# Naming of the feed-forward and router weights, the router's on-chip tensors and semaphores, and the attention denominator in a raw Bass attention plus mixture-of-experts kernel

A Trainium2 kernel in raw Bass, reviewed for correctness before it was run.

## The reference

~~~python
import numpy as np
import jax
import jax.numpy as jnp
def _softmax(x, axis=-1):
    return jax.nn.softmax(x, axis=axis)
def _gelu(x):
    return jax.nn.gelu(x, approximate=True)
def _silu(x):
    return jax.nn.silu(x)
def _sigmoid(x):
    return jax.nn.sigmoid(x)
def _layernorm(x, axis=-1, eps=1e-05):
    m = jnp.mean(x, axis=axis, keepdims=True)
    v = jnp.var(x, axis=axis, keepdims=True)
    return (x - m) / jnp.sqrt(v + eps)
def _scatter_add(tgt, idx, src, axis=0):
    return tgt.at[idx].add(src)
def _segment_sum(src, seg, n):
    return jax.ops.segment_sum(src, seg, n)
kernel_name = 'mk_adaln_ffn_d1_seqx_r8_d5fad7'
def setup_inputs(seed: int=0):
    np.random.seed(seed)
    _w = jnp.asarray
    def _rec_inputs():
        import jax
        import jax.numpy as jnp
        _rk = jax.random.key(seed)
        x = -0.0002928 + 1 * jax.random.normal(jax.random.fold_in(_rk, 1), (16, 128, 128), jnp.float32)
        _lenS = 128 - jax.random.randint(jax.random.fold_in(_rk, 7), (16,), 0, max(1, 128 // 4) + 1, jnp.int32)
        _lenS2 = 128 - jax.random.randint(jax.random.fold_in(_rk, 8), (16,), 0, max(1, 128 // 4) + 1, jnp.int32)
        cond_64 = -0.0184271 + 1.00439 * jax.random.normal(jax.random.fold_in(_rk, 12), (16, 64), jnp.float32)
        _validS = jnp.arange(128)[None, :] < _lenS[:, None]
        _validS2 = jnp.arange(128)[None, :] < _lenS2[:, None]
        _causal = jnp.tril(jnp.ones((128, 128), dtype=bool))
        mask_BxS_bf1 = jnp.ones((16, 128), dtype=bool)
        return (x, cond_64, mask_BxS_bf1)
    x, cond_64, mask_BxS_bf1 = _rec_inputs()
    def _L0_cond_setup():
        import jax, jax.numpy as jnp
        import numpy as np
        DIM = 128
        HEADS = 16
        DIM_HEAD = 64
        SCALE = 8.0
        def ln(x, g, eps=1e-05):
            mean = x.mean(axis=-1, keepdims=True)
            var = ((x - mean) ** 2).mean(axis=-1, keepdims=True)
            return (x - mean) * jax.lax.rsqrt(var + eps) * g
        def l2norm(t):
            n = jnp.maximum(jnp.linalg.norm(t, axis=-1, keepdims=True), 1e-12)
            return t / n
        def rel_pos_bias(n, w0, b0, g0, w1, b1, g1, w2, b2, dtype):
            pos = jnp.arange(-n + 1, n, dtype=dtype)[:, None]
            h = jax.nn.silu(ln(pos @ w0 + b0, g0))
            h = jax.nn.silu(ln(h @ w1 + b1, g1))
            h = h @ w2 + b2
            i = jnp.arange(n)
            idx = i[:, None] - i[None, :] + n - 1
            bias = h[idx]
            return jnp.transpose(bias, (2, 0, 1))
        key = jax.random.key(seed)
        ks = jax.random.split(key, 16)
        b, n = (2, 256)
        inner = HEADS * DIM_HEAD
        s = 0.02
        return {'x': jax.random.normal(ks[0], (b, n, DIM), jnp.float32), 'mask': jnp.ones((b, n), dtype=bool), 'g_norm': jnp.ones((DIM,), jnp.float32), 'Wq': jax.random.normal(ks[1], (DIM, inner), jnp.float32) * s, 'Wkv': jax.random.normal(ks[2], (DIM, 2 * DIM_HEAD), jnp.float32) * s, 'q_scale': jnp.ones((DIM_HEAD,), jnp.float32), 'k_scale': jnp.ones((DIM_HEAD,), jnp.float32), 'null_kv': jax.random.normal(ks[3], (2, DIM_HEAD), jnp.float32), 'null_attn_bias': jax.random.normal(ks[4], (HEADS,), jnp.float32), 'w0': jax.random.normal(ks[5], (1, DIM), jnp.float32) * s, 'b0': jnp.zeros((DIM,), jnp.float32), 'g0': jnp.ones((DIM,), jnp.float32), 'w1': jax.random.normal(ks[6], (DIM, DIM), jnp.float32) * s, 'b1': jnp.zeros((DIM,), jnp.float32), 'g1': jnp.ones((DIM,), jnp.float32), 'w2': jax.random.normal(ks[7], (DIM, HEADS), jnp.float32) * s, 'b2': jnp.zeros((HEADS,), jnp.float32), 'Wout': jax.random.normal(ks[8], (inner, DIM), jnp.float32) * s, 'g_out': jnp.ones((DIM,), jnp.float32)}
    _L0_cond_all = _L0_cond_setup()
    _L0_cond_in = {k: v for k, v in _L0_cond_all.items() if k in ('g_norm', 'Wq', 'Wkv', 'q_scale', 'k_scale', 'null_attn_bias', 'w0', 'b0', 'g0', 'w1', 'b1', 'g1', 'w2', 'b2', 'Wout', 'g_out')}
    del _L0_cond_all
    def _L0_ffn_setup():
        import jax, jax.numpy as jnp
        import numpy as np
        H, I, E_ROUTED, TOP_K = (128, 352, 7, 2)
        B, S = (4, 256)
        def _expert(h, g, u, d):
            return jnp.einsum('...i,hi->...h', jax.nn.silu(h @ g.T) * (h @ u.T), d)
        key = jax.random.key(seed)
        ks = jax.random.split(key, 10)
        sc = 0.02
        return {'x': jax.random.normal(ks[0], (B, S, H), dtype=jnp.float32), 'sg': jax.random.normal(ks[1], (I, H), dtype=jnp.float32) * sc, 'su': jax.random.normal(ks[2], (I, H), dtype=jnp.float32) * sc, 'sd': jax.random.normal(ks[3], (H, I), dtype=jnp.float32) * sc, 'rg': jax.random.normal(ks[4], (E_ROUTED, I, H), dtype=jnp.float32) * sc, 'ru': jax.random.normal(ks[5], (E_ROUTED, I, H), dtype=jnp.float32) * sc, 'rd': jax.random.normal(ks[6], (E_ROUTED, H, I), dtype=jnp.float32) * sc, 'wr': jax.random.normal(ks[7], (E_ROUTED, H), dtype=jnp.float32) * sc, 'rb': jnp.zeros((E_ROUTED,), dtype=jnp.float32)}
    _L0_ffn_all = _L0_ffn_setup()
    _L0_ffn_in = {k: v for k, v in _L0_ffn_all.items() if k in ('sg', 'su', 'sd', 'rg', 'ru', 'rd', 'wr', 'rb')}
    del _L0_ffn_all
    return {'x': x, 'cond_64': cond_64, 'mask_BxS_bf1': mask_BxS_bf1, 'L0_cond_g_norm': _L0_cond_in['g_norm'], 'L0_cond_Wq': _L0_cond_in['Wq'], 'L0_cond_Wkv': _L0_cond_in['Wkv'], 'L0_cond_q_scale': _L0_cond_in['q_scale'], 'L0_cond_k_scale': _L0_cond_in['k_scale'], 'L0_cond_null_attn_bias': _L0_cond_in['null_attn_bias'], 'L0_cond_w0': _L0_cond_in['w0'], 'L0_cond_b0': _L0_cond_in['b0'], 'L0_cond_g0': _L0_cond_in['g0'], 'L0_cond_w1': _L0_cond_in['w1'], 'L0_cond_b1': _L0_cond_in['b1'], 'L0_cond_g1': _L0_cond_in['g1'], 'L0_cond_w2': _L0_cond_in['w2'], 'L0_cond_b2': _L0_cond_in['b2'], 'L0_cond_Wout': _L0_cond_in['Wout'], 'L0_cond_g_out': _L0_cond_in['g_out'], 'L0_ffn_sg': _L0_ffn_in['sg'], 'L0_ffn_su': _L0_ffn_in['su'], 'L0_ffn_sd': _L0_ffn_in['sd'], 'L0_ffn_rg': _L0_ffn_in['rg'], 'L0_ffn_ru': _L0_ffn_in['ru'], 'L0_ffn_rd': _L0_ffn_in['rd'], 'L0_ffn_wr': _L0_ffn_in['wr'], 'L0_ffn_rb': _L0_ffn_in['rb']}
def reference(x, cond_64, mask_BxS_bf1, L0_cond_g_norm, L0_cond_Wq, L0_cond_Wkv, L0_cond_q_scale, L0_cond_k_scale, L0_cond_null_attn_bias, L0_cond_w0, L0_cond_b0, L0_cond_g0, L0_cond_w1, L0_cond_b1, L0_cond_g1, L0_cond_w2, L0_cond_b2, L0_cond_Wout, L0_cond_g_out, L0_ffn_sg, L0_ffn_su, L0_ffn_sd, L0_ffn_rg, L0_ffn_ru, L0_ffn_rd, L0_ffn_wr, L0_ffn_rb):
    import jax
    import jax.numpy as jnp
    def _L0_cond_ref(x, mask, g_norm, Wq, Wkv, q_scale, k_scale, null_kv, null_attn_bias, w0, b0, g0, w1, b1, g1, w2, b2, Wout, g_out):
        import jax, jax.numpy as jnp
        import numpy as np
        DIM = 128
        HEADS = 16
        DIM_HEAD = 64
        SCALE = 8.0
        def ln(x, g, eps=1e-05):
            mean = x.mean(axis=-1, keepdims=True)
            var = ((x - mean) ** 2).mean(axis=-1, keepdims=True)
            return (x - mean) * jax.lax.rsqrt(var + eps) * g
        def l2norm(t):
            n = jnp.maximum(jnp.linalg.norm(t, axis=-1, keepdims=True), 1e-12)
            return t / n
        def rel_pos_bias(n, w0, b0, g0, w1, b1, g1, w2, b2, dtype):
            pos = jnp.arange(-n + 1, n, dtype=dtype)[:, None]
            h = jax.nn.silu(ln(pos @ w0 + b0, g0))
            h = jax.nn.silu(ln(h @ w1 + b1, g1))
            h = h @ w2 + b2
            i = jnp.arange(n)
            idx = i[:, None] - i[None, :] + n - 1
            bias = h[idx]
            return jnp.transpose(bias, (2, 0, 1))
        b, n, _ = x.shape
        xn = ln(x, g_norm)
        q = (xn @ Wq).reshape(b, n, HEADS, DIM_HEAD).transpose(0, 2, 1, 3)
        kv = xn @ Wkv
        k, v = (kv[..., :DIM_HEAD], kv[..., DIM_HEAD:])
        nk = jnp.broadcast_to(null_kv[0], (b, 1, DIM_HEAD))
        nv = jnp.broadcast_to(null_kv[1], (b, 1, DIM_HEAD))
        k = jnp.concatenate([nk, k], axis=1)
        v = jnp.concatenate([nv, v], axis=1)
        q = l2norm(q) * q_scale
        k = l2norm(k) * k_scale
        sim = jnp.einsum('bhid,bjd->bhij', q, k) * SCALE
        bias = rel_pos_bias(n, w0, b0, g0, w1, b1, g1, w2, b2, q.dtype)
        null_bias = jnp.broadcast_to(null_attn_bias[:, None, None], (HEADS, n, 1))
        attn_bias = jnp.concatenate([null_bias, bias], axis=-1)
        sim = sim + attn_bias
        neg = -jnp.finfo(sim.dtype).max
        causal = jnp.triu(jnp.ones((n, n + 1), dtype=bool), k=2)
        sim = jnp.where(causal, neg, sim)
        m = jnp.pad(mask, ((0, 0), (1, 0)), constant_values=True)[:, None, None, :]
        sim = jnp.where(m, sim, neg)
        attn = jax.nn.softmax(sim, axis=-1)
        out = jnp.einsum('bhij,bjd->bhid', attn, v)
        out = out.transpose(0, 2, 1, 3).reshape(b, n, HEADS * DIM_HEAD)
        return ln(out @ Wout, g_out)
    def _L0_ffn_ref(x, sg, su, sd, rg, ru, rd, wr, rb):
        import jax, jax.numpy as jnp
        import numpy as np
        H, I, E_ROUTED, TOP_K = (128, 352, 7, 2)
        B, S = (4, 256)
        def _expert(h, g, u, d):
            return jnp.einsum('...i,hi->...h', jax.nn.silu(h @ g.T) * (h @ u.T), d)
        shared_out = _expert(x, sg, su, sd)
        logits = x @ wr.T + rb
        probs = jax.nn.softmax(logits, axis=-1)
        scores, idx = jax.lax.top_k(probs, TOP_K)
        scores = scores / scores.sum(axis=-1, keepdims=True)
        w = jnp.sum(scores[..., None] * jax.nn.one_hot(idx, E_ROUTED, dtype=x.dtype), axis=-2)
        out = shared_out
        for e in range(E_ROUTED):
            out = out + w[..., e:e + 1] * _expert(x, rg[e], ru[e], rd[e])
        return out
    x = x + _L0_ffn_ref(_L0_cond_ref(x, mask_BxS_bf1, L0_cond_g_norm, L0_cond_Wq, L0_cond_Wkv, L0_cond_q_scale, L0_cond_k_scale, cond_64, L0_cond_null_attn_bias, L0_cond_w0, L0_cond_b0, L0_cond_g0, L0_cond_w1, L0_cond_b1, L0_cond_g1, L0_cond_w2, L0_cond_b2, L0_cond_Wout, L0_cond_g_out), L0_ffn_sg, L0_ffn_su, L0_ffn_sd, L0_ffn_rg, L0_ffn_ru, L0_ffn_rd, L0_ffn_wr, L0_ffn_rb)
    return x
_drawn_inputs = setup_inputs
def setup_inputs(seed=0):
    import zlib
    import numpy as np
    out = dict(_drawn_inputs(seed))
    spreads = {'L0_cond_g_norm': (1.0, 0.6),
     'L0_cond_q_scale': (1.0, 0.6),
     'L0_cond_k_scale': (1.0, 0.6),
     'L0_cond_b0': (0.0, 0.8),
     'L0_cond_g0': (1.0, 0.6),
     'L0_cond_b1': (0.0, 0.8),
     'L0_cond_g1': (1.0, 0.6),
     'L0_cond_b2': (0.0, 0.8),
     'L0_cond_g_out': (1.0, 0.6),
     'L0_ffn_rb': (0.0, 0.8)}
    factors = {'cond_64': 5.284,
     'L0_cond_Wq': 4.954,
     'L0_cond_Wkv': 4.99,
     'L0_cond_null_attn_bias': 7.435,
     'L0_cond_w0': 8.0,
     'L0_cond_w1': 8.0,
     'L0_cond_w2': 8.0,
     'L0_cond_Wout': 4.501,
     'L0_ffn_sg': 5.387,
     'L0_ffn_su': 5.578,
     'L0_ffn_sd': 5.518,
     'L0_ffn_rg': 7.768,
     'L0_ffn_ru': 7.69,
     'L0_ffn_rd': 7.66,
     'L0_ffn_wr': 8.0}
    for name, (base, spread) in spreads.items():
        noise = np.random.default_rng([zlib.crc32(name.encode()), seed]).standard_normal(out[name].shape)
        drawn = base * np.exp(spread * noise) if base else spread * noise
        out[name] = jnp.asarray(drawn.astype(out[name].dtype))
    for name, factor in factors.items():
        out[name] = (out[name] * factor).astype(out[name].dtype)
    return out
~~~

## The kernel before

This version passed the check below.

Parts that the change does not touch are left out, as marked.

~~~python
from contextlib import ExitStack
import concourse.bass as bass
from concourse import mybir
ALU = mybir.AluOpType
ACT = mybir.ActivationFunctionType
AX_X = mybir.AxisListType.X
F32 = mybir.dt.float32
F32R = mybir.dt.float32r
I32 = mybir.dt.int32
U32 = mybir.dt.uint32
P = 128
NEG = -1e30
EPS = 1e-5
NORM_GUARD_SQ = 1e-24
RSQRT_MAGIC = float(0x5F3759DF)
def need(eng, sem, value):
    if not isinstance(value, int) or value > 0:
        eng.wait_ge(sem, value)
def adaln_ffn_kernel(nc: bass.Bass, x, cond, mask, g_norm, wq, wkv, q_scale, k_scale, null_bias, w0, b0, g0,
                     w1, b1, g1, w2, b2, wout, g_out, sg, su, sd, rg, ru, rd, wr, rb, out):
    NB, S, D = x.shape
    H = null_bias.shape[0]
    DH = cond.shape[1]
    HD = H * DH
    NE, I, _ = rg.shape
    assert S == P and D == P and 2 * DH == P
    SCALE = 8.0
    KEYS = S + 1
    VW = DH + 1
    HC = 4
    NCH = H // HC
    QT = HD // P
    HALF = QT // 2
    STAGES = 4
    PEEL = 4
    CHAIN = 11
    SMALL_DMAS, MLP_DMAS, EXPERT_DMAS = 4, 13, 5
    ICH = 3
    IC = -(-I // ICH)
    E = NE + 1
    ctx = ExitStack()
    with ctx:
        def sb(name, shape, dt=F32):
            return ctx.enter_context(nc.sbuf_tensor(name, shape, dt))
        def sem(name):
            return ctx.enter_context(nc.semaphore(name))
        def shared(tile, at, *shape, parts=P):
            n = 1
            for k in shape:
                n *= k
            dims = " ".join(f"d{k}" for k in range(len(shape)))
            return tile[0:parts, at:at + n].rearrange(f"p ({dims}) -> p {dims}", **{f"d{k}": v for k, v in enumerate(shape)})
        bank = [ctx.enter_context(nc.psum_tensor(f"bank{i}", [P, 512], F32)) for i in range(8)]
        bias_dram = nc.dram_tensor("bias_rows", (H, P, 2 * P), F32, kind="Internal").ap()
# ... lines 55 to 65 left out
        KB = sb("KB", [P, NB, 2, KEYS])
        V1 = sb("V1", [P, NB, VW])
        NV = sb("NV", [H, H, VW])
        bias = sb("bias", [P, H, KEYS])
        biasm_space = sb("biasm_space", [P, 2 * H * KEYS])
        biasm = shared(biasm_space, 0, 2, H, KEYS)
        kdup = shared(biasm_space, 0, NB + 1, 2, DH)
        madd = sb("madd", [P, NB, KEYS])
        b2r = sb("b2r", [P, H])
# ... lines 75 to 88 left out
        sq = sb("sq", [P, QT * P])
        mask_u8 = sq[:, 0:NB * S // 4].bitcast(mask.dtype).rearrange("p (b s) -> p b s", b=NB)
        hsel = sb("hsel", [P, QT, H])
        rn = sb("rn", [P, 2, H])
        rt = sb("rt", [P, 3, 32])
        p_space = sb("p_space", [P, 2 * H * KEYS])
        Pb = shared(p_space, 0, 2, H, KEYS)
        squares = shared(p_space, 0, NB, D)
        ksq = shared(p_space, H * KEYS, NB + 1, DH)
        mx = sb("mx", [P, 2, H])
        pT = sb("pT", [P, 2, HC * P])
        pnT = sb("pnT", [H, P])
        rden = sb("rden", [P, HC])
        o_space = sb("o_space", [P, 2 * HD])
        o_sb = shared(o_space, 0, 2, HD)
        draw = shared(o_space, 0, 2, ICH * IC)
        oT_space = sb("oT_space", [P, 2 * QT * P])
        oT = shared(oT_space, 0, 2, QT * P)
        graw = shared(oT_space, 0, 2, 2, ICH, D, parts=IC)
        y_sb = xn
        GH = sb("GH", [P, E, 2, I], F32R)
        GL = sb("GL", [P, E, 2, I], F32R)
        DT = sb("DT", [IC, E, ICH, D])
        YT = xnT
        yh = sb("yh", [P, 2, P], F32R)
        yl = sb("yl", [P, 2, P], F32R)
        act_sb = shared(biasm_space, 0, 2, I)
        h_sb = shared(biasm_space, 2 * I, 2, ICH * IC)
        hT = shared(biasm_space, 2 * I + 2 * ICH * IC, 2, ICH * P, parts=IC)
        W = sb("W", [P, NB, E])
        wr_sb = sb("wr_sb", [NE, D])
        wrT = sb("wrT", [P, NE + 1])
        rbr = sb("rbr", [P, NE])
        L = shared(o_space, 0, NB, NE + 1)
        top = shared(o_space, NB * (NE + 1), NB, 8)
        topi = sb("topi", [P, NB, 8], U32)
        rw = sb("rw", [P, 6, NB])
        iota7 = sb("iota7", [P, NE])
        oh = shared(o_space, 2 * NB * (NE + 1), 2, NB, NE)
        gor = sb("gor", [P, D])
        dma_x, dma_wq, dma_small, dma_mask, dma_mlp, dma_wo, dma_wr = (sem(n) for n in (
            "dma_x", "dma_wq", "dma_small", "dma_mask", "dma_mlp", "dma_wo", "dma_wr"))
        dma_expert = [sem(f"dma_expert{i}") for i in range(2)]
        bias_stored, bias_loaded, out_stored = sem("bias_stored"), sem("bias_loaded"), sem("out_stored")
        const_made, pool_step, dve_step, act_step, pe_step = (sem(n) for n in (
            "const_made", "pool_step", "dve_step", "act_step", "pe_step"))
        mask_made = sem("mask_made")
        expert_turned, expert_high, expert_low, expert_down = (sem(n) for n in (
            "expert_turned", "expert_high", "expert_low", "expert_down"))
        q_made, q_kept, q_squared, sumsq_made, rnorm_step, rnorm_made = (sem(n) for n in (
            "q_made", "q_kept", "q_squared", "sumsq_made", "rnorm_step", "rnorm_made"))
        biasm_made, scored, biased, maxed, shifted, exped = (sem(n) for n in (
            "biasm_made", "scored", "biased", "maxed", "shifted", "exped"))
        p_turned, p_kept, pn_turned, pn_kept, mixed, den_made, o_kept = (sem(n) for n in (
            "p_turned", "p_kept", "pn_turned", "pn_kept", "mixed", "den_made", "o_kept"))
        o_turned, oT_kept, y_made, y_kept = (sem(n) for n in ("o_turned", "oT_kept", "y_made", "y_kept"))
        yh_made, yl_made, gate_made, up_made, silu_made, h_made, h_turned, hT_kept, down_made, fin_made = (
            sem(n) for n in ("yh_made", "yl_made", "gate_made", "up_made", "silu_made", "h_made", "h_turned",
                             "hT_kept", "down_made", "fin_made"))
        (mlp_normed, mlp_active, mlp_turned, mlp_kept, mlp_made, hrev_made, w_scaled, x_centred, x_squared, x_normed,
         x_turned, xT_kept, kv_made, k_kept, k_squared, k_normed, k_turned, kT_kept, y_centred, y_squared, y_normed,
         y_turned, yT_kept, wr_turned, wr_kept, logits_made, gap_made, gap_exped) = (sem(n) for n in (
             "mlp_normed mlp_active mlp_turned mlp_kept mlp_made hrev_made w_scaled x_centred x_squared x_normed "
             "x_turned xT_kept kv_made k_kept k_squared k_normed k_turned kT_kept y_centred y_squared y_normed "
             "y_turned yT_kept wr_turned wr_kept logits_made gap_made gap_exped").split())
        block = ctx.enter_context(nc.Block())
        def spread(ap, n):
            return ap.unsqueeze(2).to_broadcast([ap.shape[0], ap.shape[1], n])
        def row(v, n=P):
            return bass.AP(v.tensor, v.offset, [[0, n], [1, v.shape[-1]]])
        def run_steps(eng, step):
            for t in range(PEEL):
                step(t, t % 2, lambda k, t=t: 0 <= t - k < NB)
            with eng.Fori(0, (NB - PEEL) // 2) as i:
                for p in range(2):
                    step(2 * i + (PEEL + p), p, lambda k: True)
            for t in range(NB, NB + STAGES):
                step(t, t % 2, lambda k, t=t: 0 <= t - k < NB)
        def load_expert(sp, e, p):
            full = (ICH - 1) * IC
            if isinstance(e, int) and e == 0:
                ups, down = (sg, su), sd
            else:
                ups = tuple(w[bass.ds(e - 1, 1), :, :].rearrange("a i d -> (a i) d") for w in (rg, ru))
                down = rd[bass.ds(e - 1, 1), :, :].rearrange("a h i -> (a h) i")
            for k, src in enumerate(ups):
                sp.dma_start(graw[:, p, k, 0:ICH - 1, :],
                             src[0:full, :].rearrange("(c p) d -> p c d", p=IC)).then_inc(dma_expert[p], 16)
                sp.dma_start(graw[0:I - full, p, k, ICH - 1, :], src[full:I, :]).then_inc(dma_expert[p], 16)
            sp.dma_start(draw[:, p, 0:I], down).then_inc(dma_expert[p], 16)
        @block.sync
        def _(sp):
            sp.dma_start(xs[:, :, :], x.rearrange("b s d -> s b d")).then_inc(dma_x, 16)
            sp.dma_start(wq_sb[:, :], wq).then_inc(dma_wq, 16)
            sp.dma_start(wkv_sb[:, :], wkv).then_inc(dma_wq, 16)
            sp.dma_start(gcol[:, :], g_norm.rearrange("(p a) -> p a", a=1)).then_inc(dma_wq, 16)
            sp.dma_start(kq[:, 0, :], row(q_scale)).then_inc(dma_small, 16)
            sp.dma_start(kq[:, 1, :], row(k_scale)).then_inc(dma_small, 16)
            sp.dma_start(kraw[:, NB, :], row(cond[0, :])).then_inc(dma_small, 16)
            sp.dma_start(NV[:, :, 0:DH], bass.AP(cond.tensor, cond[1, :].offset, [[0, H], [0, H], [1, DH]])).then_inc(dma_small, 16)
            for w in range(2):
                load_expert(sp, w, w)
# ... lines 191 to 196 left out
            sp.wait_ge(bias_stored, 16)
            sp.dma_start(bias[:, :, 0:S], bass.AP(bias_dram.tensor, P - 1, [[2 * P - 1, P], [2 * P * P, H], [1, S]])).then_inc(bias_loaded, 16)
            with sp.Fori(0, NB) as b:
                sp.wait_ge(fin_made, b + 1)
                sp.dma_start(out[bass.ds(b, 1), :, :].rearrange("a s d -> s (a d)"),
                             xs[:, bass.ds(b, 1), :].rearrange("p a d -> p (a d)")).then_inc(out_stored, 16)
            sp.wait_ge(out_stored, 16 * NB)
        @block.gpsimd
        def _(pool):
# ... lines 206 to 217 left out
            nc.gpsimd.affine_select(out=hsel[:, :, :], in_=hsel[:, :, :], compare_op=ALU.is_ge, fill=0.0, base=DH - 1,
                                    pattern=[[-2 * DH, QT], [DH, H]], channel_multiplier=-1).then_inc(const_made, 1)
            nc.gpsimd.iota(pos[:, :], pattern=[[0, 1]], base=P - 1, channel_multiplier=-1,
                           allow_small_or_imprecise_dtypes=True).then_inc(const_made, 1)
            nc.gpsimd.iota(iota7[:, :], pattern=[[1, NE]], base=0, channel_multiplier=0,
                           allow_small_or_imprecise_dtypes=True).then_inc(const_made, 1)
            nc.gpsimd.memset(V1[:, :, DH:VW], 1.0).then_inc(const_made, 1)
            nc.gpsimd.memset(draw[:, :, I:ICH * IC], 0.0).then_inc(const_made, 1)
            nc.gpsimd.memset(KB[:, :, :, :], 0.0).then_inc(const_made, 1)
            nc.gpsimd.memset(hrevT[:, P:2 * P], NEG).then_inc(const_made, 1)
            nc.gpsimd.memset(W[:, :, 0:1], 1.0).then_inc(const_made, 1)
            nc.gpsimd.memset(madd[:, :, S:KEYS], 0.0).then_inc(const_made, 1)
            nc.gpsimd.memset(NV[:, :, DH:VW], 1.0).then_inc(const_made, 1)
            pool.wait_ge(dma_small, 16 * SMALL_DMAS)
            pool.wait_ge(const_made, 11)
# ... lines 233 to 238 left out
            def step(t, p, on):
                if on(0):
                    need(pool, biased, NCH * (t - 1))
                    nc.gpsimd.tensor_tensor(biasm[:, p, :, :], bias[:, :, :],
                                            madd[:, bass.ds(t, 1), :].to_broadcast([P, H, KEYS]),
                                            ALU.add).then_inc(biasm_made, 1)
                if on(1):
                    for c in range(NCH):
                        pool.wait_ge(maxed, NCH * (t - 1) + c + 1)
                        v = Pb[:, 1 - p, c * HC:(c + 1) * HC, :]
                        nc.gpsimd.tensor_tensor(v, v, spread(mx[:, 1 - p, c * HC:(c + 1) * HC], KEYS),
                                                ALU.subtract).then_inc(shifted, 1)
            run_steps(pool, step)
        def high_y(act, b, p):
            nc.scalar.activation(yh[:, p, :], YT[:, bass.ds(b * P, P)], ACT.Copy).then_inc(yh_made, 1)
        def keep_hT(act, n, q):
            act.wait_ge(h_turned, n + 1)
            nc.scalar.activation(hT[:, q, :], bank[4 + q][0:IC, 0:ICH * P], ACT.Copy).then_inc(hT_kept, 1)
        def keep_expert(act, e):
            for k in range(2):
                act.wait_ge(expert_turned, 3 * e + k + 1)
                nc.scalar.activation(GH[:, bass.ds(e, 1), k, :].rearrange("p a i -> p (a i)"), bank[4 + k][:, 0:I],
                                     ACT.Copy).then_inc(expert_high, 1)
            act.wait_ge(expert_turned, 3 * e + 3)
            nc.scalar.activation(DT[:, bass.ds(e, 1), :, :].rearrange("p a c d -> p (a c d)"),
                                 bank[6][0:IC, 0:ICH * P], ACT.Copy).then_inc(expert_down, 1)
        @block.scalar
        def _(act):
            act.dma_start(mask_u8[:, :, :], bass.AP(mask.tensor, 0, [[0, P], [S, NB], [1, S]])).then_inc(dma_mask, 16)
            for k, v in enumerate((b0, g0, b1, g1)):
                act.dma_start(mlp_r[:, k, :], row(v)).then_inc(dma_mlp, 16)
            act.dma_start(mlp_r[:, 4, :], row(w0[0, :])).then_inc(dma_mlp, 16)
            act.dma_start(mlp_w[:, 0, :], w1).then_inc(dma_mlp, 16)
            act.dma_start(w2_sb[:, :], w2).then_inc(dma_mlp, 16)
            act.dma_start(b2r[:, :], row(b2)).then_inc(dma_mlp, 16)
            act.dma_start(nullb[:, :], row(null_bias)).then_inc(dma_mlp, 16)
            act.dma_start(gor[:, :], row(g_out)).then_inc(dma_mlp, 16)
            act.dma_start(rbr[:, :], row(rb)).then_inc(dma_mlp, 16)
            act.dma_start(wr_sb[:, :], wr).then_inc(dma_mlp, 16)
            act.dma_start(wo_sb[:, :, :], wout.rearrange("(t p) n -> p t n", p=P)).then_inc(dma_mlp, 16)
            act.wait_ge(mlp_normed, 1)
            nc.scalar.activation(hA[:, :], hA[:, :], ACT.Silu).then_inc(mlp_active, 1)
            act.wait_ge(mlp_normed, 2)
            nc.scalar.activation(hA[:, :], hA[:, :], ACT.Silu).then_inc(mlp_active, 1)
            act.wait_ge(x_centred, 1)
            nc.scalar.activation(squares[:, :, :], xn[:, :, :], ACT.Square).then_inc(x_squared, 1)
            for g in range(NB // 4):
                act.wait_ge(x_turned, g + 1)
                nc.scalar.activation(xnT[:, g * 512:(g + 1) * 512], bank[g % 4][:, :], ACT.Copy).then_inc(xT_kept, 1)
            act.wait_ge(k_kept, 4)
            act.wait_ge(dma_small, 16 * SMALL_DMAS)
# ... lines 290 to 295 left out
            def step(t, p, on):
# ... lines 297 to 301 left out
                for c in range(NCH):
# ... lines 303 to 319 left out
                                             ACT.Copy).then_inc(oT_kept, 1)
                    if on(1):
                        act.wait_ge(shifted, NCH * (t - 1) + c + 1)
                        v = Pb[:, q, c * HC:(c + 1) * HC, :]
                        nc.scalar.activation(v, v, ACT.Exp).then_inc(exped, 1)
            run_steps(act, step)
            act.wait_ge(y_centred, 1)
            nc.scalar.activation(squares[:, :, :], y_sb[:, :, :], ACT.Square).then_inc(y_squared, 1)
            for g in range(NB // 4):
                act.wait_ge(y_turned, g + 1)
                nc.scalar.activation(YT[:, g * 512:(g + 1) * 512], bank[g % 4][:, :], ACT.Copy).then_inc(yT_kept, 1)
            act.wait_ge(gap_made, 1)
            nc.scalar.activation(rw[:, 1, :], rw[:, 0, :], ACT.Exp).then_inc(gap_exped, 1)
            with act.Fori(0, NB // 2) as i:
                for p in range(2):
                    b = 2 * i + p
                    for e in range(E):
                        if e == 0 and p == 0:
                            high_y(act, b, 0)
                            high_y(act, b + 1, 1)
                        n = E * b + e
                        act.wait_ge(gate_made, n + 1)
                        if p or e > 1:
                            act.wait_ge(h_made, n - 1)
                        nc.scalar.activation(act_sb[:, e % 2, :], bank[2 * (e % 2)][:, 0:I], ACT.Silu).then_inc(silu_made, 1)
# ... lines 345 to 349 left out
        def _(dve):
# ... lines 351 to 356 left out
            def rsqrt(y, v, tmp, own):
                own(nc.vector.tensor_scalar(tmp.bitcast(I32), v.bitcast(I32), 1, None, ALU.logical_shift_right))
                own(nc.vector.tensor_scalar(y.bitcast(I32), tmp.bitcast(I32), -1.0, RSQRT_MAGIC, ALU.mult, ALU.add))
                for k in range(3):
                    own(nc.vector.tensor_tensor(tmp, y, y, ALU.mult))
                    own(nc.vector.scalar_tensor_tensor(tmp, tmp, -0.5, v, ALU.mult, ALU.mult))
                    last = nc.vector.scalar_tensor_tensor(y, tmp, 1.5, y, ALU.add, ALU.mult)
                    if k < 2:
                        own(last)
                return last
            dve.wait_ge(dma_mask, 16)
            nc.vector.tensor_scalar(madd[:, :, 0:S], mask_u8[:, :, :], 1.0, -NEG, ALU.subtract, ALU.mult).then_inc(mask_made, 1)
            def layer_norm_small(g):
                own(nc.vector.bn_stats(bst[:, :], hA[:, :]))
# ... lines 371 to 373 left out
                own(nc.vector.tensor_scalar(hA[:, :], hA[:, :], bmv[:, 0:1], brs[:, 1:2], ALU.subtract, ALU.mult))
                nc.vector.tensor_tensor(hA[:, :], hA[:, :], mlp_r[:, g, :], ALU.mult).then_inc(mlp_normed, 1)
            dve.wait_ge(dma_mlp, 16 * MLP_DMAS)
            nc.vector.tensor_copy(bias[:, :, S], nullb[:, :]).then_inc(mask_made, 1)
# ... lines 378 to 388 left out
            dve.wait_ge(mlp_made, 2)
            nc.vector.tensor_tensor(hrev[:, :], bank[7][:, 0:H], b2r[:, :], ALU.add).then_inc(mlp_kept, 1)
            dve.wait_ge(mlp_turned, 3)
            nc.vector.tensor_copy(hrevT[:, 0:P], bank[7][0:H, 0:P]).then_inc(hrev_made, 1)
            dve.wait_ge(dma_wq, 48)
            nc.vector.tensor_scalar(wq_sb[:, :], wq_sb[:, :], gcol[:, 0:1], None, ALU.mult).then_inc(w_scaled, 1)
            nc.vector.tensor_scalar(wkv_sb[:, :], wkv_sb[:, :], gcol[:, 0:1], None, ALU.mult).then_inc(w_scaled, 1)
            dve.wait_ge(dma_small, 16 * SMALL_DMAS)
            own(nc.vector.tensor_tensor(kq[:, 2, :], kq[:, 0, :], kq[:, 1, :], ALU.mult))
# ... lines 398 to 400 left out
            own(nc.vector.tensor_scalar(ma, ma, 1.0 / D, None, ALU.mult))
            nc.vector.tensor_tensor(xn[:, :, :], xs[:, :, :], spread(ma, D), ALU.subtract).then_inc(x_centred, 1)
            dve.wait_ge(x_squared, 1)
            own(nc.vector.tensor_reduce(va, squares[:, :, :], AX_X, ALU.add))
            own(nc.vector.tensor_scalar(va, va, 1.0 / D, EPS, ALU.mult, ALU.add))
            own(rsqrt(ra, va, ta, own))
            nc.vector.tensor_tensor(xn[:, :, :], xn[:, :, :], spread(ra, D), ALU.mult).then_inc(x_normed, 1)
            for g in range(NB // 4):
                dve.wait_ge(kv_made, g + 1)
                kv = bank[g % 4][:, :].rearrange("p (b n) -> p b n", b=4)
                nc.vector.tensor_copy(kraw[:, 4 * g:4 * g + 4, :], kv[:, :, 0:DH])
                nc.vector.tensor_copy(V1[:, 4 * g:4 * g + 4, 0:DH], kv[:, :, DH:2 * DH]).then_inc(k_kept, 1)
            dve.wait_ge(k_squared, 1)
            vk, tk, rk = (stat[:, 4 + k, 0:NB + 1] for k in range(3))
# ... lines 415 to 434 left out
            def low_expert(e):
                for k in range(2):
                    dve.wait_ge(expert_high, 2 * e + k + 1)
                    nc.vector.tensor_tensor(GL[:, bass.ds(e, 1), k, :].rearrange("p a i -> p (a i)"),
                                            bank[4 + k][:, 0:I],
                                            GH[:, bass.ds(e, 1), k, :].rearrange("p a i -> p (a i)").bitcast(F32),
                                            ALU.subtract).then_inc(expert_low, 1)
            for e in range(2):
                low_expert(e)
# ... lines 444 to 446 left out
            def step(t, p, on):
                q = 1 - p
                for c in range(NCH):
                    if on(1):
                        n = NCH * (t - 1) + c
                        dve.wait_ge(scored, n + 1)
                        if c == 0:
# ... lines 454 to 457 left out
                            need(dve, shifted, NCH * (t - 2))
                        for k in range(HC):
                            h = c * HC + k
                            src = bank[2 * (c % 2) + k // 2][:, (k % 2) * KEYS:(k % 2 + 1) * KEYS]
                            last = nc.vector.scalar_tensor_tensor(Pb[:, q, h, :], src, rn[:, q, h:h + 1],
                                                                  biasm[:, q, h, :], ALU.mult, ALU.add)
                        last.then_inc(biased, 1)
                        dve.wait_ge(biased, n + 1)
                        nc.vector.tensor_reduce(mx[:, q, c * HC:(c + 1) * HC], Pb[:, q, c * HC:(c + 1) * HC, :],
                                                AX_X, ALU.max).then_inc(maxed, 1)
                    if on(2):
                        n = NCH * (t - 2) + c
                        dve.wait_ge(mixed, n + 1)
                        av = bank[6][:, 0:HC * VW].rearrange("p (h d) -> p h d", h=HC)
                        need(dve, o_kept, n)
                        nc.vector.reciprocal(rden[:, :], av[:, :, DH]).then_inc(den_made, 1)
                        dve.wait_ge(den_made, n + 1)
                        if c == 0:
                            need(dve, o_turned, 2 * (t - 3))
                        nc.vector.tensor_tensor(o_sb[:, p, c * HC * DH:(c + 1) * HC * DH].rearrange("p (h d) -> p h d", h=HC),
                                                av[:, :, 0:DH], spread(rden[:, :], DH), ALU.mult).then_inc(o_kept, 1)
                    if c == 1 and on(4):
                        dve.wait_ge(y_made, t - 3)
                        nc.vector.tensor_copy(y_sb[:, bass.ds(t - 4, 1), :].rearrange("p a d -> p (a d)"),
                                              bank[7][:, 0:D]).then_inc(y_kept, 1)
                    if c == 2 and on(0):
                        links = 0
                        def link(ins):
                            nonlocal links
                            links += 1
                            ins.then_inc(rnorm_step, 1)
                            dve.wait_ge(rnorm_step, CHAIN * t + links)
                        dve.wait_ge(sumsq_made, t + 1)
                        link(nc.vector.tensor_scalar(rt[:, 0, 0:H], bank[7][:, 0:H], NORM_GUARD_SQ, None, ALU.max))
                        rsqrt(rn[:, p, :], rt[:, 0, 0:H], rt[:, 1, 0:H], link).then_inc(rnorm_made, 1)
                        assert links == CHAIN
            run_steps(dve, step)
            dve.wait_ge(y_kept, NB)
            own(nc.vector.tensor_reduce(ma, y_sb[:, :, :], AX_X, ALU.add))
            own(nc.vector.tensor_scalar(ma, ma, 1.0 / D, None, ALU.mult))
            nc.vector.tensor_tensor(y_sb[:, :, :], y_sb[:, :, :], spread(ma, D), ALU.subtract).then_inc(y_centred, 1)
            dve.wait_ge(y_squared, 1)
            own(nc.vector.tensor_reduce(va, squares[:, :, :], AX_X, ALU.add))
            own(nc.vector.tensor_scalar(va, va, 1.0 / D, EPS, ALU.mult, ALU.add))
            own(rsqrt(ra, va, ta, own))
            own(nc.vector.tensor_tensor(y_sb[:, :, :], y_sb[:, :, :], spread(ra, D), ALU.mult))
            nc.vector.tensor_tensor(y_sb[:, :, :], y_sb[:, :, :], gor[:, :].unsqueeze(1).to_broadcast([P, NB, D]),
                                    ALU.mult).then_inc(y_normed, 1)
            own(nc.vector.memset(L[:, :, NE:NE + 1], NEG))
            dve.wait_ge(wr_turned, 1)
            nc.vector.tensor_copy(wrT[:, 0:NE], bank[4][:, 0:NE]).then_inc(wr_kept, 1)
            dve.wait_ge(logits_made, 1)
            own(nc.vector.tensor_tensor(L[:, :, 0:NE], bank[5][:, 0:NB * NE].rearrange("p (b e) -> p b e", b=NB),
                                        rbr[:, :].unsqueeze(1).to_broadcast([P, NB, NE]), ALU.add))
            for b in range(NB):
                last = nc.vector.max(top[:, b, :], L[:, b, :])
            own(last)
            for b in range(NB):
                last = nc.vector.max_index(topi[:, b, :], top[:, b, :], L[:, b, :])
            own(last)
            nc.vector.tensor_tensor(rw[:, 0, :], top[:, :, 1], top[:, :, 0], ALU.subtract).then_inc(gap_made, 1)
            nc.vector.tensor_copy(rw[:, 4, :], topi[:, :, 0])
            own(nc.vector.tensor_copy(rw[:, 5, :], topi[:, :, 1]))
            for k in range(2):
                last = nc.vector.tensor_tensor(oh[:, k, :, :], spread(rw[:, 4 + k, :], NE),
                                               iota7[:, :].unsqueeze(1).to_broadcast([P, NB, NE]), ALU.is_equal)
            own(last)
            dve.wait_ge(gap_exped, 1)
            own(nc.vector.tensor_scalar(rw[:, 2, :], rw[:, 1, :], 1.0, None, ALU.add))
            own(nc.vector.reciprocal(rw[:, 2, :], rw[:, 2, :]))
            own(nc.vector.tensor_tensor(rw[:, 3, :], rw[:, 2, :], rw[:, 1, :], ALU.mult))
            for k in range(2):
                last = nc.vector.tensor_tensor(oh[:, k, :, :], oh[:, k, :, :], spread(rw[:, 2 + k, :], NE), ALU.mult)
            own(last)
            own(nc.vector.tensor_tensor(W[:, :, 1:E], oh[:, 0, :, :], oh[:, 1, :, :], ALU.add))
            own(nc.vector.memset(h_sb[:, :, I:ICH * IC], 0.0))
            with dve.Fori(0, NB // 2) as i:
                for p in range(2):
                    b = 2 * i + p
                    if p == 0:
                        for k in range(2):
                            dve.wait_ge(yh_made, b + k + 1)
                            nc.vector.tensor_tensor(yl[:, k, :], YT[:, bass.ds((b + k) * P, P)], yh[:, k, :].bitcast(F32),
                                                    ALU.subtract).then_inc(yl_made, 1)
                    for e in range(E):
                        n = E * b + e
# ... lines 544 to 547 left out
                        nc.vector.scalar_tensor_tensor(h_sb[:, e % 2, 0:I], act_sb[:, e % 2, :],
                                                       W[:, bass.ds(b, 1), e], bank[2 * (e % 2) + 1][:, 0:I],
                                                       ALU.mult, ALU.mult).then_inc(h_made, 1)
                    dve.wait_ge(down_made, b + 1)
                    xb = xs[:, bass.ds(b, 1), :].rearrange("p a d -> p (a d)")
                    nc.vector.tensor_tensor(xb, bank[6 + p][:, 0:D], xb, ALU.add).then_inc(fin_made, 1)
        @block.tensor
        def _(pe):
            def turn(out, in_):
                n = in_.shape[0]
                return nc.tensor.transpose(out, in_, ident[0:n, 0:n])
            def mm(out, a, b, start, stop):
                return nc.tensor.matmul(out, a, b, start=start, stop=stop, skip_group_check=True)
            pe.wait_ge(const_made, 11)
            pe.wait_ge(dma_mlp, 16 * MLP_DMAS)
            for k, w in enumerate((mlp_w[:, 0, :], w2_sb[:, :])):
                pe.wait_ge(mlp_active, k + 1)
                turn(bank[7][:, 0:P], hA[:, :]).then_inc(mlp_turned, 1)
                pe.wait_ge(mlp_kept, k + 1)
                mm(bank[7][:, 0:w.shape[1]], hB[:, :], w, True, True).then_inc(mlp_made, 1)
            pe.wait_ge(mlp_kept, 3)
            turn(bank[7][0:H, 0:P], hrev[:, :]).then_inc(mlp_turned, 1)
            pe.wait_ge(x_normed, 1)
            for b in range(NB):
# ... lines 572 to 612 left out
            def step(t, p, on):
# ... lines 614 to 616 left out
                if on(2):
                    pe.wait_ge(exped, NCH * (t - 1))
                    need(pe, rnorm_made, min(t, NB) if isinstance(t, int) else t)
                    turn(bank[7][0:H, 0:P], Pb[:, p, :, S]).then_inc(pn_turned, 1)
                for c in range(NCH):
                    if on(1):
# ... lines 623 to 646 left out
                    if c >= 2 and on(3):
                        if c == 2:
                            pe.wait_ge(o_kept, NCH * (t - 2))
                            pe.wait_ge(q_kept, 2 * t + 2 if not isinstance(t, int) or t < NB else 2 * NB)
                        else:
                            pass
                        need(pe, oT_kept, 2 * (t - 3) + c - 2)
                        for k in range(HALF):
                            tile = (c - 2) * HALF + k
                            last = turn(bank[4][:, k * P:(k + 1) * P], o_sb[:, q, tile * P:(tile + 1) * P])
                        last.then_inc(o_turned, 1)
                    if on(2):
                        n = NCH * (t - 2) + c
                        pe.wait_ge(p_kept, n + 1)
                        pe.wait_ge(pn_kept, t - 1)
                        need(pe, o_kept, n)
                        mm(bank[6][:, 0:HC * VW], pnT[:, :],
                           NV[:, c * HC:(c + 1) * HC, :].rearrange("p h d -> p (h d)"), True, False)
                        for k in range(HC):
                            last = mm(bank[6][:, k * VW:(k + 1) * VW], pT[:, c % 2, k * P:(k + 1) * P],
                                      V1[:, bass.ds(t - 2, 1), :].rearrange("p a d -> p (a d)"), False, k == HC - 1)
                        last.then_inc(mixed, 1)
                    if c == 0 and on(4):
# ... lines 670 to 672 left out
                        for k in range(QT):
                            last = mm(bank[7][:, 0:D], oT[:, p, k * P:(k + 1) * P], wo_sb[:, k, :], k == 0, k == QT - 1)
                        last.then_inc(y_made, 1)
                    if c == 1 and on(0):
                        pe.wait_ge(q_squared, 2 * t + 2)
                        need(pe, y_kept, t - 3)
                        if not isinstance(t, int) or t >= 2:
                            pe.wait_ge(pn_kept, t - 1)
                        for k in range(QT):
                            last = mm(bank[7][:, 0:H], sq[:, k * P:(k + 1) * P], hsel[:, k, :], k == 0, k == QT - 1)
                        last.then_inc(sumsq_made, 1)
            run_steps(pe, step)
            turn(bank[4][:, 0:NE], wr_sb[:, :]).then_inc(wr_turned, 1)
            pe.wait_ge(y_normed, 1)
            for b in range(NB):
                last = turn(bank[b // 4][:, (b % 4) * P:(b % 4 + 1) * P], y_sb[:, b, :])
                if b % 4 == 3:
                    last.then_inc(y_turned, 1)
            pe.wait_ge(wr_kept, 1)
            for b in range(NB):
                if b % 4 == 0:
                    pe.wait_ge(yT_kept, b // 4 + 1)
                last = mm(bank[5][:, b * NE:(b + 1) * NE], YT[:, b * P:(b + 1) * P], wrT[:, 0:NE], True, True)
            last.then_inc(logits_made, 1)
            def gate_up(b, e, p, n, guard):
                pe.wait_ge(yl_made, b + 1)
                if guard:
                    pe.wait_ge(h_made, n - 1)
                for k, made in ((0, gate_made), (1, up_made)):
                    o = bank[2 * (e % 2) + k][:, 0:I]
                    mm(o, yh[:, p, :], GH[:, e, k, :], True, False)
                    mm(o, yh[:, p, :], GL[:, e, k, :], False, False)
                    mm(o, yl[:, p, :], GH[:, e, k, :], False, True).then_inc(made, 1)
            def turn_h(n, q, guard):
                pe.wait_ge(h_made, n + 1)
                if guard:
                    pe.wait_ge(hT_kept, n - 1)
                for c in range(ICH):
                    last = turn(bank[4 + q][0:IC, c * P:(c + 1) * P], h_sb[:, q, c * IC:(c + 1) * IC])
                last.then_inc(h_turned, 1)
            def down(n, e, p, guard):
                pe.wait_ge(hT_kept, n + 1)
                if guard:
                    pe.wait_ge(fin_made, guard)
                for c in range(ICH):
                    last = mm(bank[6 + p][:, 0:D], hT[:, e % 2, c * P:(c + 1) * P], DT[:, e, c, :],
                              e == 0 and c == 0, e == E - 1 and c == ICH - 1)
                return last
# ... lines 721 to 732 left out
_INS = ['x', 'cond_64', 'mask_BxS_bf1', 'L0_cond_g_norm', 'L0_cond_Wq', 'L0_cond_Wkv', 'L0_cond_q_scale',
# ... lines 734 to 736 left out
_OUTS = [((16, 128, 128), 'float32')]
def kernel(**inputs):
# ... lines 739 to 744 left out
    for name in _INS:
        a = _np.ascontiguousarray(inputs[name])
        arrays[f"in_{name}_dram"] = a
        args.append(nc.dram_tensor(f"in_{name}_dram", a.shape, _mybir.dt.from_np(a.dtype), kind="ExternalInput").ap())
    for i, (shape, dtype) in enumerate(_OUTS):
        dt = _mybir.dt.from_np(_np.dtype(dtype))
        args.append(nc.dram_tensor(f"out_{i}_dram", shape, dt, kind="ExternalOutput").ap())
# ... lines 752 to 756 left out
~~~

## The change

The change gives descriptive names to the eight feed-forward inputs, to the router's weight tiles, to the two router semaphores, to the scratch that turns the two best logits into mixing shares, and to the reciprocal of the softmax denominator. Shapes, dtypes, allocation order, instruction order and semaphore targets are meant to stay as they were. The aim is that the emitted program is the same and the source reads more easily.

~~~diff
--- before.py
+++ after.py
@@ -16,14 +16,14 @@
 def need(eng, sem, value):
     if not isinstance(value, int) or value > 0:
         eng.wait_ge(sem, value)
 def adaln_ffn_kernel(nc: bass.Bass, x, cond, mask, g_norm, wq, wkv, q_scale, k_scale, null_bias, w0, b0, g0,
-                     w1, b1, g1, w2, b2, wout, g_out, sg, su, sd, rg, ru, rd, wr, rb, out):
+                     w1, b1, g1, w2, b2, wout, g_out, shared_gate, shared_up, shared_down, routed_gate, routed_up, routed_down, router_w, router_bias, out):
     NB, S, D = x.shape
     H = null_bias.shape[0]
     DH = cond.shape[1]
     HD = H * DH
-    NE, I, _ = rg.shape
+    NE, I, _ = routed_gate.shape
     assert S == P and D == P and 2 * DH == P
     SCALE = 8.0
     KEYS = S + 1
     VW = DH + 1
@@ -97,9 +97,9 @@
         ksq = shared(p_space, H * KEYS, NB + 1, DH)
         mx = sb("mx", [P, 2, H])
         pT = sb("pT", [P, 2, HC * P])
         pnT = sb("pnT", [H, P])
-        rden = sb("rden", [P, HC])
+        inv_den = sb("inv_den", [P, HC])
         o_space = sb("o_space", [P, 2 * HD])
         o_sb = shared(o_space, 0, 2, HD)
         draw = shared(o_space, 0, 2, ICH * IC)
         oT_space = sb("oT_space", [P, 2 * QT * P])
@@ -115,15 +115,15 @@
         act_sb = shared(biasm_space, 0, 2, I)
         h_sb = shared(biasm_space, 2 * I, 2, ICH * IC)
         hT = shared(biasm_space, 2 * I + 2 * ICH * IC, 2, ICH * P, parts=IC)
         W = sb("W", [P, NB, E])
-        wr_sb = sb("wr_sb", [NE, D])
-        wrT = sb("wrT", [P, NE + 1])
+        router_sb = sb("router_sb", [NE, D])
+        router_wT = sb("router_wT", [P, NE + 1])
         rbr = sb("rbr", [P, NE])
         L = shared(o_space, 0, NB, NE + 1)
         top = shared(o_space, NB * (NE + 1), NB, 8)
         topi = sb("topi", [P, NB, 8], U32)
-        rw = sb("rw", [P, 6, NB])
+        share = sb("share", [P, 6, NB])
         iota7 = sb("iota7", [P, NE])
         oh = shared(o_space, 2 * NB * (NE + 1), 2, NB, NE)
         gor = sb("gor", [P, D])
         dma_x, dma_wq, dma_small, dma_mask, dma_mlp, dma_wo, dma_wr = (sem(n) for n in (
@@ -146,12 +146,12 @@
             sem(n) for n in ("yh_made", "yl_made", "gate_made", "up_made", "silu_made", "h_made", "h_turned",
                              "hT_kept", "down_made", "fin_made"))
         (mlp_normed, mlp_active, mlp_turned, mlp_kept, mlp_made, hrev_made, w_scaled, x_centred, x_squared, x_normed,
          x_turned, xT_kept, kv_made, k_kept, k_squared, k_normed, k_turned, kT_kept, y_centred, y_squared, y_normed,
-         y_turned, yT_kept, wr_turned, wr_kept, logits_made, gap_made, gap_exped) = (sem(n) for n in (
+         y_turned, yT_kept, router_turned, router_kept, logits_made, gap_made, gap_exped) = (sem(n) for n in (
              "mlp_normed mlp_active mlp_turned mlp_kept mlp_made hrev_made w_scaled x_centred x_squared x_normed "
              "x_turned xT_kept kv_made k_kept k_squared k_normed k_turned kT_kept y_centred y_squared y_normed "
-             "y_turned yT_kept wr_turned wr_kept logits_made gap_made gap_exped").split())
+             "y_turned yT_kept router_turned router_kept logits_made gap_made gap_exped").split())
         block = ctx.enter_context(nc.Block())
         def spread(ap, n):
             return ap.unsqueeze(2).to_broadcast([ap.shape[0], ap.shape[1], n])
         def row(v, n=P):
@@ -166,12 +166,12 @@
                 step(t, t % 2, lambda k, t=t: 0 <= t - k < NB)
         def load_expert(sp, e, p):
             full = (ICH - 1) * IC
             if isinstance(e, int) and e == 0:
-                ups, down = (sg, su), sd
+                ups, down = (shared_gate, shared_up), shared_down
             else:
-                ups = tuple(w[bass.ds(e - 1, 1), :, :].rearrange("a i d -> (a i) d") for w in (rg, ru))
-                down = rd[bass.ds(e - 1, 1), :, :].rearrange("a h i -> (a h) i")
+                ups = tuple(w[bass.ds(e - 1, 1), :, :].rearrange("a i d -> (a i) d") for w in (routed_gate, routed_up))
+                down = routed_down[bass.ds(e - 1, 1), :, :].rearrange("a h i -> (a h) i")
             for k, src in enumerate(ups):
                 sp.dma_start(graw[:, p, k, 0:ICH - 1, :],
                              src[0:full, :].rearrange("(c p) d -> p c d", p=IC)).then_inc(dma_expert[p], 16)
                 sp.dma_start(graw[0:I - full, p, k, ICH - 1, :], src[full:I, :]).then_inc(dma_expert[p], 16)
@@ -272,10 +272,10 @@
             act.dma_start(w2_sb[:, :], w2).then_inc(dma_mlp, 16)
             act.dma_start(b2r[:, :], row(b2)).then_inc(dma_mlp, 16)
             act.dma_start(nullb[:, :], row(null_bias)).then_inc(dma_mlp, 16)
             act.dma_start(gor[:, :], row(g_out)).then_inc(dma_mlp, 16)
-            act.dma_start(rbr[:, :], row(rb)).then_inc(dma_mlp, 16)
-            act.dma_start(wr_sb[:, :], wr).then_inc(dma_mlp, 16)
+            act.dma_start(rbr[:, :], row(router_bias)).then_inc(dma_mlp, 16)
+            act.dma_start(router_sb[:, :], router_w).then_inc(dma_mlp, 16)
             act.dma_start(wo_sb[:, :, :], wout.rearrange("(t p) n -> p t n", p=P)).then_inc(dma_mlp, 16)
             act.wait_ge(mlp_normed, 1)
             nc.scalar.activation(hA[:, :], hA[:, :], ACT.Silu).then_inc(mlp_active, 1)
             act.wait_ge(mlp_normed, 2)
@@ -328,9 +328,9 @@
             for g in range(NB // 4):
                 act.wait_ge(y_turned, g + 1)
                 nc.scalar.activation(YT[:, g * 512:(g + 1) * 512], bank[g % 4][:, :], ACT.Copy).then_inc(yT_kept, 1)
             act.wait_ge(gap_made, 1)
-            nc.scalar.activation(rw[:, 1, :], rw[:, 0, :], ACT.Exp).then_inc(gap_exped, 1)
+            nc.scalar.activation(share[:, 1, :], share[:, 0, :], ACT.Exp).then_inc(gap_exped, 1)
             with act.Fori(0, NB // 2) as i:
                 for p in range(2):
                     b = 2 * i + p
                     for e in range(E):
@@ -469,14 +469,14 @@
                         n = NCH * (t - 2) + c
                         dve.wait_ge(mixed, n + 1)
                         av = bank[6][:, 0:HC * VW].rearrange("p (h d) -> p h d", h=HC)
                         need(dve, o_kept, n)
-                        nc.vector.reciprocal(rden[:, :], av[:, :, DH]).then_inc(den_made, 1)
+                        nc.vector.reciprocal(inv_den[:, :], av[:, :, DH]).then_inc(den_made, 1)
                         dve.wait_ge(den_made, n + 1)
                         if c == 0:
                             need(dve, o_turned, 2 * (t - 3))
                         nc.vector.tensor_tensor(o_sb[:, p, c * HC * DH:(c + 1) * HC * DH].rearrange("p (h d) -> p h d", h=HC),
-                                                av[:, :, 0:DH], spread(rden[:, :], DH), ALU.mult).then_inc(o_kept, 1)
+                                                av[:, :, 0:DH], spread(inv_den[:, :], DH), ALU.mult).then_inc(o_kept, 1)
                     if c == 1 and on(4):
                         dve.wait_ge(y_made, t - 3)
                         nc.vector.tensor_copy(y_sb[:, bass.ds(t - 4, 1), :].rearrange("p a d -> p (a d)"),
                                               bank[7][:, 0:D]).then_inc(y_kept, 1)
@@ -503,10 +503,10 @@
             own(nc.vector.tensor_tensor(y_sb[:, :, :], y_sb[:, :, :], spread(ra, D), ALU.mult))
             nc.vector.tensor_tensor(y_sb[:, :, :], y_sb[:, :, :], gor[:, :].unsqueeze(1).to_broadcast([P, NB, D]),
                                     ALU.mult).then_inc(y_normed, 1)
             own(nc.vector.memset(L[:, :, NE:NE + 1], NEG))
-            dve.wait_ge(wr_turned, 1)
-            nc.vector.tensor_copy(wrT[:, 0:NE], bank[4][:, 0:NE]).then_inc(wr_kept, 1)
+            dve.wait_ge(router_turned, 1)
+            nc.vector.tensor_copy(router_wT[:, 0:NE], bank[4][:, 0:NE]).then_inc(router_kept, 1)
             dve.wait_ge(logits_made, 1)
             own(nc.vector.tensor_tensor(L[:, :, 0:NE], bank[5][:, 0:NB * NE].rearrange("p (b e) -> p b e", b=NB),
                                         rbr[:, :].unsqueeze(1).to_broadcast([P, NB, NE]), ALU.add))
             for b in range(NB):
@@ -514,21 +514,21 @@
             own(last)
             for b in range(NB):
                 last = nc.vector.max_index(topi[:, b, :], top[:, b, :], L[:, b, :])
             own(last)
-            nc.vector.tensor_tensor(rw[:, 0, :], top[:, :, 1], top[:, :, 0], ALU.subtract).then_inc(gap_made, 1)
-            nc.vector.tensor_copy(rw[:, 4, :], topi[:, :, 0])
-            own(nc.vector.tensor_copy(rw[:, 5, :], topi[:, :, 1]))
+            nc.vector.tensor_tensor(share[:, 0, :], top[:, :, 1], top[:, :, 0], ALU.subtract).then_inc(gap_made, 1)
+            nc.vector.tensor_copy(share[:, 4, :], topi[:, :, 0])
+            own(nc.vector.tensor_copy(share[:, 5, :], topi[:, :, 1]))
             for k in range(2):
-                last = nc.vector.tensor_tensor(oh[:, k, :, :], spread(rw[:, 4 + k, :], NE),
+                last = nc.vector.tensor_tensor(oh[:, k, :, :], spread(share[:, 4 + k, :], NE),
                                                iota7[:, :].unsqueeze(1).to_broadcast([P, NB, NE]), ALU.is_equal)
             own(last)
             dve.wait_ge(gap_exped, 1)
-            own(nc.vector.tensor_scalar(rw[:, 2, :], rw[:, 1, :], 1.0, None, ALU.add))
-            own(nc.vector.reciprocal(rw[:, 2, :], rw[:, 2, :]))
-            own(nc.vector.tensor_tensor(rw[:, 3, :], rw[:, 2, :], rw[:, 1, :], ALU.mult))
+            own(nc.vector.tensor_scalar(share[:, 2, :], share[:, 1, :], 1.0, None, ALU.add))
+            own(nc.vector.reciprocal(share[:, 2, :], share[:, 2, :]))
+            own(nc.vector.tensor_tensor(share[:, 3, :], share[:, 2, :], share[:, 1, :], ALU.mult))
             for k in range(2):
-                last = nc.vector.tensor_tensor(oh[:, k, :, :], oh[:, k, :, :], spread(rw[:, 2 + k, :], NE), ALU.mult)
+                last = nc.vector.tensor_tensor(oh[:, k, :, :], oh[:, k, :, :], spread(share[:, 2 + k, :], NE), ALU.mult)
             own(last)
             own(nc.vector.tensor_tensor(W[:, :, 1:E], oh[:, 0, :, :], oh[:, 1, :, :], ALU.add))
             own(nc.vector.memset(h_sb[:, :, I:ICH * IC], 0.0))
             with dve.Fori(0, NB // 2) as i:
@@ -681,19 +681,19 @@
                         for k in range(QT):
                             last = mm(bank[7][:, 0:H], sq[:, k * P:(k + 1) * P], hsel[:, k, :], k == 0, k == QT - 1)
                         last.then_inc(sumsq_made, 1)
             run_steps(pe, step)
-            turn(bank[4][:, 0:NE], wr_sb[:, :]).then_inc(wr_turned, 1)
+            turn(bank[4][:, 0:NE], router_sb[:, :]).then_inc(router_turned, 1)
             pe.wait_ge(y_normed, 1)
             for b in range(NB):
                 last = turn(bank[b // 4][:, (b % 4) * P:(b % 4 + 1) * P], y_sb[:, b, :])
                 if b % 4 == 3:
                     last.then_inc(y_turned, 1)
-            pe.wait_ge(wr_kept, 1)
+            pe.wait_ge(router_kept, 1)
             for b in range(NB):
                 if b % 4 == 0:
                     pe.wait_ge(yT_kept, b // 4 + 1)
-                last = mm(bank[5][:, b * NE:(b + 1) * NE], YT[:, b * P:(b + 1) * P], wrT[:, 0:NE], True, True)
+                last = mm(bank[5][:, b * NE:(b + 1) * NE], YT[:, b * P:(b + 1) * P], router_wT[:, 0:NE], True, True)
             last.then_inc(logits_made, 1)
             def gate_up(b, e, p, n, guard):
                 pe.wait_ge(yl_made, b + 1)
                 if guard:
~~~

## The check

The check is the build for the chip, then a run in the instruction-level simulator with its race detector on. The run must end, and the outputs must be finite and agree with the reference within bounds. The ways it can end:

A. it passes
B. a data race: two accesses to the same memory (SBUF, PSUM or DRAM) that nothing orders, a PSUM bank conflict among them
C. a semaphore race: a wait that different increments can meet, or an increment or clear that is not ordered with a wait and can change what the wait sees
D. deadlock or hang: instructions wait on each other for ever, whether the build finds the cycle, the simulator stops, or the run times out
E. NaN or inf turns up in an output or on the way
F. wrong values: finite, but they differ from the reference by more than the check allows
G. a read of memory that was never written or still holds another tile's data, or an access out of bounds
H. the build refuses the kernel: no space, an operand or instruction that the hardware rules do not allow, or a check of the builder such as low-precision accumulation
I. the chip stops the program with an error

## The review, before the run

The predecessor passed. A fault must therefore come from a binding that changed, a use that was missed, a name that collides, or an edit hidden among the renames. Each hunk was compared token by token.

**Argument binding.** The old order `sg, su, sd, rg, ru, rd, wr, rb, out` becomes `shared_gate, shared_up, shared_down, routed_gate, routed_up, routed_down, router_w, router_bias, out`. The order is the same. The wrapper collects `args` in `_INS` order with `args.append(...)`, so the call does not depend on parameter names. `NE, I, _ = routed_gate.shape` still gives 7 and 352.

**Expert loads.** `ups, down = (shared_gate, shared_up), shared_down` keeps gate at k=0 and up at k=1. The routed branch maps `(routed_gate, routed_up)` and `routed_down` the same way. Each expert still issues 2·2+1 = 5 DMAs, which matches `EXPERT_DMAS`. With IC=118, `full` is 236 and the tail is 116 rows, as before.

**ACT queue loads.** `rbr` comes from `router_bias` and `router_sb` from `router_w`. The count on `dma_mlp` is 4+9 = 13. The target `16 * MLP_DMAS` = 208 needs all of them. PE and DVE both wait for it before any use of `router_sb` or `rbr`.

**Semaphore unpacking.** The target tuple and the name string were both edited, at the same position: `yT_kept router_turned router_kept logits_made`. No later semaphore shifts. `router_turned` has one increment by PE and one wait by DVE at 1. `router_kept` has one increment by DVE and one wait by PE at 1.

**Router tiles.** `router_sb` is [7,128]. `turn` writes `bank[4][:, 0:NE]`, DVE copies that to `router_wT[:, 0:NE]`, and PE reads it after `pe.wait_ge(router_kept, 1)`. The spare column of `router_wT` is never read in the visible code, so there is no uninitialised read there.

**Mixing shares, `share` [P,6,16].**
- DVE writes row 0 and signals `gap_made`. ACT reads row 0, writes row 1 and signals `gap_exped`.
- In the meantime DVE writes only rows 4 and 5, which are disjoint from ACT's rows. The `own` on row 5 precedes the `is_equal` pair.
- Row 1 is read after `dve.wait_ge(gap_exped, 1)`. Rows 2 and 3 are chained by `own`.
- All row numbers match the old `rw`. The result is 1/(1+e) and e/(1+e), which is the normalised top-2 softmax.

**Denominator, `inv_den` [P,4].** It is rewritten only after `need(dve, o_kept, n)`, and its reader waits on `den_made` n+1. Both uses were renamed.

**Collisions.** `shared` is the view helper. `share` and `shared_gate` are different identifiers, so `shared(o_space, ...)` still calls the helper. No visible local is named `share`, `router_*` or `inv_den`. The new tensor and semaphore name strings are unique in the visible code.

**Allocation and numerics.** The renamed `sb` calls sit on the same lines with the same shapes and dtypes, so SBUF offsets and aliases do not move. No instruction, immediate or dtype changes. PSUM bank use, accumulation flags and the 11-link `rnorm_step` chain are untouched: 1 clamp plus 10 inside `rsqrt`.

**Least trusted place.** The omitted lines deserve the least trust, because an old name such as `rd`, `wr_sb` or `rw` left there would raise a NameError while the kernel is built. The known consumers are all visible: weights in `load_expert` and the ACT loads, `router_sb` in the PE turn, `router_wT` in the logits matmul, and `share` in the ACT exp and DVE tail. The stages around the omissions (constants, MLP, query/key work, the expert-turn loop, the gate/up/down loop) have no reason to touch these names. The old `dma_wr` keeps its name in both tuple and string, so it does not dangle.

Chances: A 0.96, B 0.005, C 0.005, D 0.005, E 0.002, F 0.006, G 0.002, H 0.014, I 0.001.

Forecast: A

## The result

The version passed the check.

## Why

The diff renames identifiers and two kinds of label string, and changes nothing else. Every changed line keeps its call, slice, immediate, dtype and semaphore target. Lines left out of the listing but absent from the diff are the same text as in the version that passed.

**Arguments.** The signature keeps its order, with only the names replaced. `shared_gate`, `shared_up`, `routed_gate` and `routed_up` stay gate first, so index k keeps its meaning in `for k, src in enumerate(ups):`. Gate and up have equal shapes. A swap in `(shared_gate, shared_up)` would therefore have built, put Silu on the wrong product and given wrong values. Not run.

**Router handshake.** PE turns `router_sb` into bank 4 and increments `router_turned`. DVE runs `dve.wait_ge(router_turned, 1)`, copies to `router_wT` and increments `router_kept`. PE then passes `pe.wait_ge(router_kept, 1)` before the logits matmuls. Each semaphore has one increment and one wait at 1.

Had the DVE wait been renamed to `router_kept`, the waiter would stand before its own holder in DVE order. The wait comes first, and the only increment hangs on the copy after it. DVE would wait on itself, and PE would wait at its own `router_kept` line. Not run.

**Semaphore unpacking.** The target tuple and the name string are edited at the same position, so the counts stay equal. A name dropped from only one of the two would fail the unpacking while the kernel is built. Not run.

**Mixing shares.** ACT reads row 0 of `share` after `gap_made` and writes row 1. DVE meanwhile touches rows 4 and 5, and reads row 1 only after `dve.wait_ge(gap_exped, 1)`. Rows 2 and 3 then feed `spread(share[:, 2 + k, :], NE)`. Writing `4 + k` there would have multiplied by expert indices. Not run.

**Name collision.** `share` is created before `oh = shared(o_space, ...)`. Calling the tensor `shared` would have hidden the view helper, and that line would have called a tensor. The chosen name differs by one letter, and the helper survives.

**Denominator.** `inv_den` is rewritten only after `need(dve, o_kept, n)` and read after `dve.wait_ge(den_made, n + 1)`. Both uses carry the new name.

**Leftover names.** An old name such as `rw` or `rd` in an unlisted, executed line would have raised a NameError during the build. The pass shows that none did.

The pass does not prove the emitted program identical to the earlier one instruction by instruction. No comparison of the two programs is shown, and no margin against the error bounds is printed.

## On a chip

No run on a chip is shown, so the real timing and the numerics of the chip remain open for this version as for the one before it. For one example, the Trainium skill's page "ScalarE: Activation LUTs" reports measured `exp` errors of up to 165 ULP, and nothing shown says how closely the simulator follows that table.

## The review in hindsight

The forecast was right. The deciding step was treating the diff as a binding question: "A fault must therefore come from a binding that changed, a use that was missed, a name that collides, or an edit hidden among the renames." It then checked these against the printed lines, among them argument order, the paired semaphore tuple and string, the row numbers of `share`, and `shared` against `share`; a missed use it could rule out only in the visible lines.

It placed its least trust in the omitted lines, where an old name could still stand. That was the one place the printed text could not close, and the pass closes it for every line that the build executes.

One step reached slightly past the listing. The review says "the call does not depend on parameter names", resting on `args.append(...)`. That line shows that arguments are collected by position, but the call itself is not printed. The inference was sound and the pass agrees with it.

## What to carry to other kernels

For a change that only renames, compare each hunk token by token, then check four things: positional argument order, both halves of any unpacked name list, every use of each old name, and collisions with helpers in scope. Give most care to pairs of equal shape, such as gate and up weights, because swapping them builds cleanly and changes only the values. For a renamed semaphore, recount its increments and waits, and check that no engine waits for an increment that stands later in its own order.
